# A change to a kernel

A Trainium2 kernel in raw Bass. Each change is traced through the code before it is run; then its result is given, and at the end why.

## The inputs

From the reference program:

~~~python
kernel_name = 'mk_adaln_d2_jaxref_r8_ef5b47'
~~~

The reference program's inputs, by name, type and shape:

~~~text
L0_attn_x: float32 [4, 512, 128]
L0_attn_W_q: float32 [128, 128]
L0_attn_W_dkv: float32 [128, 32]
L0_attn_W_uk: float32 [32, 128]
L0_attn_W_uv: float32 [32, 128]
L0_attn_W_o: float32 [128, 128]
L0_attn_ln_gamma: float32 [32]
L0_attn_ln_beta: float32 [32]
L0_ffn_Wr: float32 [128, 8]
L0_ffn_br: float32 [8]
L0_ffn_W1: float32 [8, 128, 256]
L0_ffn_b1: float32 [8, 256]
L0_ffn_W2: float32 [8, 256, 128]
L0_ffn_b2: float32 [8, 128]
L0_c: float32 [4, 128]
L0_wmod: float32 [128, 768]
L1_attn_w_attn: float32 [384, 128]
L1_attn_b_attn: float32 [384]
L1_attn_la_attn: float32 [32, 128]
L1_attn_lb_attn: float32 [384, 32]
L1_attn_w_proj: float32 [128, 128]
L1_attn_b_proj: float32 [128]
L1_attn_la_proj: float32 [32, 128]
L1_attn_lb_proj: float32 [128, 32]
L1_ffn_Wr: float32 [128, 8]
L1_ffn_W1: float32 [8, 128, 512]
L1_ffn_b1: float32 [8, 512]
L1_ffn_W2: float32 [8, 512, 128]
L1_ffn_b2: float32 [8, 128]
L1_c: float32 [4, 128]
L1_wmod: float32 [128, 768]
~~~

## The kernel

This version passes the check below. Parts that the changes do not touch are left out, as marked.

~~~python
from contextlib import ExitStack
import numpy as np
import concourse.bass as bass
from concourse import mybir
ALU = mybir.AluOpType
ACT = mybir.ActivationFunctionType
AX = mybir.AxisListType.X
F32 = mybir.dt.float32
BF16 = mybir.dt.bfloat16
U32 = mybir.dt.uint32
LAYERS = 2
B, T, C = 4, 512, 128
P = 128
NI = T // P
# ... lines 15 to 17 left out
NG = NH // GH
STEPS = B * NG
LAT = 32
RANK = 32
NE = 8
FC = (2, 4)
CAPACITY = int(T / NE * 1.25)
EPS = 1e-5
SCALE = 1.0 / float(np.sqrt(HD))
MASKED = -1e30
ROW = C + 4
TOKEN2, WEIGHT, FIRST = C, C + 1, C + 3
SLOTS = NE * B * CAPACITY
EMPTY = 8192.0
VW = HD + 1
VROW = NH * VW + 32 - VW
Q_PARTS = (0, 1, 0, 1, 0, 2)
K_PARTS = (0, 1, 1, 0, 2, 0)
MAX_ROW = HD * len(Q_PARTS)
HALF = 64
ROWS = MAX_ROW + 3 + NI
P_SLOTS = 20
# ... lines 40 to 45 stand in the diff
Y0_RING = 4
TURN = (0, 1, 4, 2, 5, 3, 6, 7)
NC0 = len(TURN)
def couple_tiles(c):
    return tuple(t for t in (2 * c, 2 * c + 1) if t < TILES)
HIDDEN0 = [sum(2 * len(couple_tiles(c)) for c in TURN[:m + 1]) for m in range(NC0)]
ST_UNITS = 10
COUPLES = (((0, 0, 0),), ((0, 1, 0), (0, 3, 384)), ((1, 0, 0),), ((1, 1, 0), (1, 3, 384)),
           ((0, 2, 0), (1, 2, 256)))
WHERE = {(2 * pr + v, j): (2 * k + v, c0) for k, jobs in enumerate(COUPLES) for pr, j, c0 in jobs for v in range(2)}
PACKS = dict(
    first=(("cT", LAYERS * B, P), ("ident", P, P), ("wmod_first", 2 * C, P)),
# ... lines 58 to 60 left out
    rest=(("wqkv", 3 * C, P), ("la_attn", C, RANK), ("lb_attn", 3 * C, RANK), ("la_proj", C, RANK),
          ("lb_proj", C, RANK), ("bqk", 2, P), ("bv", C, P), ("bproj", C, 1), ("wo", LAYERS * C, P),
          ("wr", LAYERS * NE, P), ("br", NE, P), ("b1_0", NE * FC[0], P), ("b1_1", NE * FC[1], P),
          ("b2_0", C, NE), ("b2_1", NE, P), ("iota8", NE, P), ("iota_s", CAPACITY, P)))
def build(nc, a, out):
    with ExitStack() as ctx:
        def sb(name, shape, dt=F32):
            return ctx.enter_context(nc.sbuf_tensor(name, shape, dt))
        def sem(name):
            return ctx.enter_context(nc.semaphore(name))
# ... lines 71 to 81 left out
        cT, ident, identb = loaded["cT"], loaded["ident"], loaded["identb"]
        mask_q, mask_k = loaded["mask_q"], loaded["mask_k"]
        before, ones = loaded["before"], loaded["ones"]
# ... lines 85 to 90 left out
        wo, wr = (loaded[n].rearrange("p (l c) -> p l c", l=LAYERS) for n in ("wo", "wr"))
        br, iota8, iota_s = loaded["br"], loaded["iota8"], loaded["iota_s"]
        b1 = [loaded[f"b1_{L}"].rearrange("p (e f) -> p e f", e=NE) for L in range(LAYERS)]
# ... lines 94 to 98 left out
        silu = sb("silu", [P, 3, LAYERS * B])
        modT = sb("modT", [P, LAYERS, 6, B])
        gates = sb("gates", [P, LAYERS * B, 2, C])
# ... lines 102 to 126 left out
        pw = sb("pw", [P, P_SLOTS, T])
        wmod = pw[:, 0:3,:].rearrange("p a n -> p (a n)").rearrange("p (l n) -> p l n", l=LAYERS)
# ... lines 129 to 132 left out
        gsign = sb("gsign", [P, LAYERS, 2, B])
        gsize = sb("gsize", [P, LAYERS, 2, B])
# ... lines 135 to 152 left out
        fetched = arrived[0:CAPACITY,:].rearrange("p (e c) -> p e c", e=NE)
# ... lines 154 to 163 left out
        is_first = sb("is_first", [CAPACITY, NE])
        home_f = sb("home_f", [CAPACITY, NE])
        home = sb("home", [CAPACITY, B, NE], U32)
        slot_w = sb("slot_w", [CAPACITY, NE, B])
        bufT = sb("bufT", [P, NE, B, CAPACITY])
# ... lines 169 to 174 left out
        most = max(len(group) for group in GROUPS) * CAPACITY
# ... lines 176 to 181 left out
        pvb = ctx.enter_context(nc.psum_tensor("pvb", [P, 512], F32))
# ... lines 183 to 189 left out
        ld_x = [sem(f"ld_x{b}") for b in range(B)]
        ld = {pack: sem(f"ld_{pack}") for pack in PACKS}
        ld_mod, ld_moe, copied = sem("ld_mod"), sem("ld_moe"), sem("copied")
        ld_exp = [sem(f"ld_exp{e}") for e in range(NE)]
        tail_q, tail_k = sem("tail_q"), sem("tail_k")
        far_ready, far_loaded, wide_ready = sem("far_ready"), sem("far_loaded"), sem("wide_ready")
        pool_init = sem("pool_init")
        act_silu, dve_silu, setup = sem("act_silu"), sem("dve_silu"), sem("setup")
        factored, factors, updated = sem("factored"), sem("factors"), sem("updated")
        pair_full = sem("pair_full")
        bank_full = sem("bank_full")
        ln_stat, ln_mv, ln_ve, ln_rstd = sem("ln_stat"), sem("ln_mv"), sem("ln_ve"), sem("ln_rstd")
        lat_stat, lat_mv, lat_ve, lat_rstd = sem("lat_stat"), sem("lat_mv"), sem("lat_ve"), sem("lat_rstd")
        lat_copied = sem("lat_copied")
        ln_xn, h_ready, latn_ready, latT_ready = sem("ln_xn"), sem("h_ready"), sem("latn_ready"), sem("latT_ready")
        rotated, biased, split, v_ready = sem("rotated"), sem("biased"), [sem(f"split_{n}") for n in "qk"], sem("v_ready")
        scr_done = [[sem(f"scr_{n}{b}") for b in range(B)] for n in "qk"]
        op_loaded = [[sem(f"op_loaded{i}_{g}") for g in range(NG)] for i in range(2)]
        reduced, msplit, m_copied = sem("reduced"), sem("msplit"), sem("m_copied")
        m_out, m_in = [sem(f"m_out{g}") for g in range(NG)], [sem(f"m_in{g}") for g in range(NG)]
        weights, pv_done, pv_copied = sem("weights"), sem("pv_done"), sem("pv_copied")
        o_step, oT_ready, gated, x_done = sem("o_step"), sem("oT_ready"), sem("gated"), sem("x_done")
        logits_read, route_step, exp_in, exp_out = sem("logits_read"), sem("route_step"), sem("exp_in"), sem("exp_out")
        tables_ready, counted, slots_ready, rest_ready = sem("tables_ready"), sem("counted"), sem("slots_ready"), sem("rest_ready")
        scattered0, row_in0 = [sem(f"scattered0_{b}") for b in range(B)], [sem(f"row_in0_{h}") for h in range(2)]
        blank_slots0, ld_b2, rest_in = sem("blank_slots0"), sem("ld_b2"), [sem(f"rest_in{n}") for n in range(W_RING)]
        xT_ready, hidden0, y0_ready = sem("xT_ready"), sem("hidden0"), sem("y0_ready")
        y0_stored, back0_in = [sem(f"y0_stored{n}") for n in range(Y0_RING)], [sem(f"back0_in{b}") for b in range(B)]
        weighed, summed0 = sem("weighed"), sem("summed0")
        chosen, pos_ready, rows_ready = sem("chosen"), sem("pos_ready"), sem("rows_ready")
        blanks, blank_slots, blank_tokens = sem("blanks"), sem("blank_slots"), sem("blank_tokens")
        tokens_read, tokens_ready = sem("tokens_read"), sem("tokens_ready")
# ... lines 222 to 227 stand in the diff
        FIRST_MOD = [(0, 0), (0, 1)]
        OTHER_MOD = [(L, j) for L in range(LAYERS) for j in range(6) if (L, j) not in FIRST_MOD]
        w1_0 = w1[:].rearrange("p (e n) -> p e n", e=NE)
        w2_0 = w2[:].rearrange("p (e k n) -> p e k n", e=NE, k=FC[0])
        w1_1 = [w1[:].rearrange("p (e n) -> p e n", e=W_SLOTS)[:, e] for e in range(W_SLOTS)] + \
               [pw[:, 10 + 2 * e,:] for e in range(NE - W_SLOTS)]
        w2_1 = [w2[:].rearrange("p (e k n) -> p e k n", e=W_SLOTS, k=FC[1])[:, e] for e in range(W_SLOTS)] + \
               [pw[:, 11 + 2 * e,:].rearrange("p (k n) -> p k n", k=FC[1]) for e in range(NE - W_SLOTS)]
        def columns(g):
# ... lines 237 to 242 stand in the diff
        def y_count(b, c):
            return NC0 * b + TURN.index(c) + 1
        def rest_count(b, j):
            n = j % W_RING
            return 64 * (b * len(range(n, REST, W_RING)) + j // W_RING + 1)
        def weights_of(tile):
            if tile < NE:
# ... lines 250 to 255 stand in the diff
        def _(sp):
            xv = a["L0_attn_x"].rearrange("b (i p) c -> b p i c", p=P)
            def load(pack):
                sp.dma_start(packs[pack][:], a[pack]).then_inc(ld[pack], 16)
            load("first")
            sp.dma_start(x[:, 0:NI,:], xv[0]).then_inc(ld_x[0], 16)
            load("latent")
# ... lines 263 to 274 left out
            for far, op in ((far_q, qop), (far_k, kop)):
                for par in range(2):
                    rows = slice(par * HALF + MAX_ROW + 3, par * HALF + ROWS)
                    for i in range(2):
                        sp.dma_start(op[rows, i], far[:].unsqueeze(1).to_broadcast([NI, NH // 2, T]))\
# ... lines 280 to 292 left out
            def operands(L, b, g):
# ... lines 294 to 298 left out
                gs = L * STEPS + b * NG + g
                if gs >= 2 * NG:
                    sp.wait_ge(pv_done, gs - 2 * NG + 1)
# ... lines 302 to 310 left out
            def load_moe():
# ... lines 312 to 315 left out
                sp.dma_start(b2_all[:], a["rest"][0:NE, at:at + C].unsqueeze(0).to_broadcast([P, NE, C])).then_inc(ld_b2, 16)
                sp.wait_ge(blanks, 2)
                sp.dma_start(slot_rows0.rearrange("(r p) c -> p r c", p=P),
                             blank[:, 1, 0:C].unsqueeze(1).to_broadcast([P, TILES, C])).then_inc(blank_slots0, 16)
                sp.dma_start(slot_rows.rearrange("(r p) c -> p r c", p=P),
                             blank[:, 0,:].unsqueeze(1).to_broadcast([P, SLOTS // P, ROW])).then_inc(blank_slots, 16)
                sp.dma_start(token_rows.rearrange("(r p) c -> p r c", p=P),
                             blank[:, 1, 0:C].unsqueeze(1).to_broadcast([P, 2 * NT, C])).then_inc(blank_tokens, 16)
            def rest_weights(b, j):
# ... lines 325 to 338 left out
                sp.dma_start(b2_rest[:, n,:], a["rest"][bass.DynSlice(e, 1), at:at + C].to_broadcast([P, C]))\
# ... lines 340 to 357 left out
            def late_experts():
                sp.wait_ge(pv_done, LAYERS * STEPS)
                for e in range(W_SLOTS, NE):
                    load_expert(e)
            def fetch(b):
                sp.wait_ge(scattered[b], 16 * 2 * NI)
                if b:
                    sp.wait_ge(buf_ready, 2 * b)
                    sp.wait_ge(slot_w_ready, b)
                else:
# ... lines 368 to 373 stand in the diff
                    sp.dma_start(back[:, b].rearrange("p i k c -> p i (k c)"),
                                 token_rows.rearrange("(b i p k) c -> b p i (k c)", b=B, i=NI, k=2)[b]).then_inc(back_in[b], 16)
            def store(b):
                ov = out.rearrange("b (i p) c -> b p i c", p=P)
                sp.wait_ge(x_done, RESIDUAL[1, 1, b] + 1)
                sp.dma_start(ov[b], x[:, b * NI:(b + 1) * NI,:]).then_inc(stored, 16)
            work = dict(split_part=split_part, operands=operands, load_rest=load_rest, load_moe=load_moe,
                        rest_weights=rest_weights, fetch0=fetch0, store0=store0, early_experts=early_experts,
                        late_experts=late_experts, fetch=fetch, bring=bring, store=store)
# ... lines 383 to 387 left out
        def _(pool):
# ... lines 389 to 432 left out
            def scatter(b, i, k):
# ... lines 434 to 437 left out
                    pool.wait_ge(rows_ready, b + 1)
                t = b * NI + i
                pool.indirect_dma_start(out=slot_rows, out_offset=bass.IndirectOffsetOnAxis(slot_at[:, k, t:t + 1], 0),
                                        in_=routed[:, t,:], in_offset=None, bounds_check=SLOTS - 1,
                                        oob_is_err=False).then_inc(scattered[b], 16)
            def expert_home(g, e):
                n = g * NE + e
# ... lines 445 to 451 stand in the diff
                                            bounds_check=2 * B * T - 1, oob_is_err=False).then_inc(homed[n % Y_BUFFERS], 16)
            def stat(L, half, b):
                n = STAT[L, half, b]
                pool.wait_ge(ln_mv, NI * (n + 1))
                nc.gpsimd.tensor_scalar(ve[:, b,:], mv[:, b,:, 1], EPS, None, ALU.add).then_inc(ln_ve, 1)
                pool.wait_ge(ln_ve, n + 1)
                nc.gpsimd.tensor_tensor(rstd[:, b,:], ve[:, b,:], negh[:], ALU.pow).then_inc(ln_rstd, 1)
            def lat(b):
                pool.wait_ge(lat_mv, NI * (b + 1))
                nc.gpsimd.tensor_scalar(lve[:], lmv[:,:, 1], EPS, None, ALU.add).then_inc(lat_ve, 1)
                pool.wait_ge(lat_ve, b + 1)
                nc.gpsimd.tensor_tensor(lrstd[:], lve[:], negh[:], ALU.pow).then_inc(lat_rstd, 1)
            def max_turn(L, s):
                b, g = divmod(s, NG)
                gs = L * STEPS + s
                pool.wait_ge(m_copied, gs + 1)
                pool.dma_start(scr_m[b, g], mT[:, s % 2,:]).then_inc(m_out[g], 16)
            def max_rows(L, s):
                b, g = divmod(s, NG)
# ... lines 471 to 487 left out
            work = dict(far_rows=far_rows, clear=clear, stat=stat, lat=lat, max_turn=max_turn, split_part=split_part,
                        max_rows=max_rows, scatter0=scatter0, gather0=gather0, scatter=scatter,
                        expert_home=expert_home)
# ... lines 491 to 494 left out
        def _(act):
# ... lines 496 to 512 left out
            def gate_factors(L, half):
                src = next_bank()
                nc.scalar.activation(gates[:, L * B:(L + 1) * B, half,:],
# ... lines 516 to 542 left out
            def scores_k(L, s, k):
                gs = L * STEPS + s
                for v in range(2):
                    src = next_bank()
                    if k == v == 0 and gs >= 2:
                        act.wait_ge(pv_done, gs - 1)
                    nc.scalar.activation(pw[:, (s % 2) * ST_UNITS + 2 * k + v,:], src[:], ACT.Exp, scale=SCALE)\
                        .then_inc(weights, 1)
            def max_turn(L, s):
                src = next_bank()
                gs = L * STEPS + s
# ... lines 554 to 561 left out
            def weigh_copy(L, s):
                gs = L * STEPS + s
                act.wait_ge(pv_done, gs + 1)
                if gs >= 2:
                    act.wait_ge(o_step, 2 * (gs - 1))
                nc.scalar.activation(oT4[:, gs % 2,:], pvb[:], ACT.Copy).then_inc(pv_copied, 1)
# ... lines 568 to 596 left out
            def dispatch(b, k):
# ... lines 598 to 604 left out
            def expert_hidden(g, e):
# ... lines 606 to 609 left out
            def expert_out(g, e):
# ... lines 611 to 620 left out
        def _(pe):
            mm = nc.tensor.matmul
# ... lines 623 to 627 left out
            def next_pair(*reader):
                n = np_[0] % 2
                np_[0] += 1
                if pair_read[n]:
                    pe.wait_ge(*pair_read[n])
                pair_read[n] = reader
                return pair[n]
# ... lines 635 to 674 left out
            def low_rank():
# ... lines 676 to 678 left out
                mm(u[:, 1, 0:C], la_proj[:], lb_proj[:], start=True, stop=True).then_inc(pair_full, 1)
# ... lines 680 to 758 left out
            def max_turn(L, s):
                dst = next_bank(m_copied, L * STEPS + s + 1)
                pe.wait_ge(msplit, 4 * (L * STEPS + s + 1))
# ... lines 762 to 785 left out
            def weigh(L, s, j):
                b, g = divmod(s, NG)
                gs = L * STEPS + s
                if j == 0:
                    if g == 0:
                        pe.wait_ge(v_ready, NI * (L * B + b + 1))
                    if gs >= 1:
                        pe.wait_ge(pv_copied, gs)
# ... lines 794 to 799 left out
                if j == NI - 1:
                    last.then_inc(pv_done, 1)
            def normalise(L, s):
                gs = L * STEPS + s
                u = next_pair(o_step, 2 * (gs + 1))
                pe.wait_ge(pv_copied, gs + 1)
                for i in range(NI):
                    last = nc.tensor.transpose(u[:, 0, i * P:(i + 1) * P], oT4[:, gs % 2, i * P:(i + 1) * P],
                                               ident[:])
                last.then_inc(pair_full, 1)
            def out_turn(L, b):
                dst = next_bank(oT_ready, L * B + b + 1)
                pe.wait_ge(o_step, 2 * (L * STEPS + (b + 1) * NG))
                for i in range(NI):
                    last = nc.tensor.transpose(dst[:, i * P:(i + 1) * P], o_nat[:, b % 2, i,:], ident[:])
                last.then_inc(bank_full, 1)
            def project(L, b):
                u = next_pair(gated, RESIDUAL[L, 0, b] + 1)
                pe.wait_ge(oT_ready, L * B + b + 1)
                if L == 1:
                    mm(u[:, 0,:].rearrange("p (i c) -> p i c", i=NI), onesf[:], bproj[:].unsqueeze(1).to_broadcast([1, NI, C]),
                       start=True, stop=False)
                for i in range(NI):
                    last = mm(u[:, 0, i * C:(i + 1) * C], oT[:, i * P:(i + 1) * P], wo[:, L,:], start=(L == 0),
                              stop=(L == 0 or i == NI - 1))
                last.then_inc(pair_full, 1)
            def logits(L, b):
                if L * B + b == 0:
                    pe.wait_ge(ld["rest"], 16)
                u = next_pair(logits_read, L * B + b + 1)
                pe.wait_ge(h_ready, TURNED[L, 1, b] + 1)
                for i in range(NI):
                    last = mm(u[:, 0, i * NE:(i + 1) * NE], hT[:, b * T + i * P:b * T + (i + 1) * P], wr[:, L,:],
                              start=True, stop=True)
                last.then_inc(pair_full, 1)
            def ranks(u, b):
                for i in range(NI):
                    dst = u[:, 0, i * NE:(i + 1) * NE]
                    last = mm(dst, before[:], sel[:, b * NI + i,:], start=True, stop=(i == 0))
                    for k in range(i):
                        last = mm(dst, ones[:], sel[:, b * NI + k,:], start=False, stop=(k == i - 1))
                return last
            def position(b):
                u = next_pair(pos_ready, b + 1)
                pe.wait_ge(chosen, B + b + 1)
                ranks(u, b).then_inc(pair_full, 1)
            def place0(b):
                u = next_pair(counted, 2 * (b + 1))
                pe.wait_ge(chosen, b + 1)
                ranks(u, b)
                for k in range(NI):
                    last = mm(u[:, 0, NI * NE:(NI + 1) * NE], ones[:], sel[:, b * NI + k,:], start=(k == 0), stop=(k == NI - 1))
                last.then_inc(pair_full, 1)
            def dispatch0(b, q):
                dst = next_bank(xT_ready, 4 * b + q + 1)
                pe.wait_ge(row_in0[q // 2], 16 * (b + 1))
                for nth, tile in enumerate(range(4 * q, min(4 * q + 4, TILES))):
                    last = nc.tensor.transpose(dst[:, nth * P:(nth + 1) * P], fetched0[:, tile % NE,:], ident[:])
                last.then_inc(bank_full, 1)
            def hidden0_of(b, c):
# ... lines 860 to 864 left out
                for nth, tile in enumerate(couple_tiles(c)):
                    if tile >= NE:
                        pe.wait_ge(rest_in[(tile - NE) % W_RING], rest_count(b, tile - NE))
                    for f in range(FC[0]):
                        at = (nth * FC[0] + f) * P
                        last = mm(dst[:, at:at + P], weights_of(tile)[0][:, f * P:(f + 1) * P],
                                  xT[:, (tile % 4) * P:(tile % 4 + 1) * P], start=True, stop=True)
                last.then_inc(bank_full, 1)
            def outputs0(b, c):
                u = next_pair(y0_ready, y_count(b, c))
                pe.wait_ge(hidden0, hidden_count(b, c))
                r = TURN.index(c) % 2
                for nth, tile in enumerate(couple_tiles(c)):
                    for f in range(FC[0]):
                        last = mm(u[:, 0, nth * C:(nth + 1) * C], hid0[:, r, nth, f], weights_of(tile)[1][:, f,:],
                                  start=(f == 0), stop=(f == FC[0] - 1))
                last.then_inc(pair_full, 1)
            def tokens():
                u = next_pair(tokens_read, 1)
                pe.wait_ge(ld["bits"], 16)
                mm(u[:, 0, 0:NT], before[:], ones[:, 0:NT], start=True, stop=True).then_inc(pair_full, 1)
            def dispatch(b, k):
                dst = next_bank(buf_ready, 2 * b + k + 1)
                if k == 0:
                    pe.wait_ge(row_in, 16 * (b + 1))
                for j in range(4):
                    last = nc.tensor.transpose(dst[:, j * CAPACITY:(j + 1) * CAPACITY], fetched[:, 4 * k + j, 0:C],
                                               ident[0:CAPACITY, 0:CAPACITY])
                last.then_inc(bank_full, 1)
            def expert_hidden(g, e):
                n = g * NE + e
                pe.wait_ge(ld_exp[e], 32)
                if e == 0:
                    pe.wait_ge(buf_ready, 2 * (GROUPS[g][-1] + 1))
                rhs = bufT[:, e, GROUPS[g][0]:GROUPS[g][-1] + 1].rearrange("p b n -> p (b n)")
                for f in range(FC[1]):
                    dst = next_bank(hidden1, FC[1] * n + f + 1)
                    mm(dst[:, 0:columns(g)], w1_1[e][:, f * P:(f + 1) * P], rhs,
                       start=True, stop=True).then_inc(bank_full, 1)
            def expert_out(g, e):
                n = g * NE + e
                dst = next_bank(yT_ready, n + 1)
                pe.wait_ge(hidden1, FC[1] * (n + 1))
                for f in range(FC[1]):
                    last = mm(dst[:, 0:columns(g)], w2_1[e][:, f,:], hid1[e % 2][:, f, 0:columns(g)],
                              start=(f == 0), stop=(f == FC[1] - 1))
# ... lines 911 to 928 stand in the diff
        @block.vector
        def _(v):
            V = nc.vector
            npair = [0]
            def next_pair():
                n = npair[0]
                npair[0] += 1
                v.wait_ge(pair_full, n + 1)
                return pair[n % 2]
            def tiles_of(b):
                return slice(b * NI, (b + 1) * NI)
            def silus():
                v.wait_ge(act_silu, 1)
                V.tensor_scalar(silu[:, 1,:], silu[:, 0,:], 1.0, None, ALU.add).then_inc(dve_silu, 1)
# ... lines 943 to 945 left out
                V.tensor_tensor(silu[:, 2,:], cT[:], silu[:, 0,:], ALU.mult).then_inc(dve_silu, 1)
            def modulation(which):
                u = next_pair()
# ... lines 949 to 952 left out
                if which == 0:
                    v.wait_ge(copied, 1)
                    V.tensor_scalar(modT[:, 0, 1,:], modT[:, 0, 1,:], 1.0, None, ALU.add).then_inc(setup, 1)
                else:
                    v.wait_ge(copied, 3)
                    V.tensor_scalar(modT[:, 0, 4,:], modT[:, 0, 4,:], 1.0, None, ALU.add).then_inc(setup, 1)
                    V.tensor_scalar(modT[:, 1, 1::3,:], modT[:, 1, 1::3,:], 1.0, None, ALU.add).then_inc(setup, 1)
                    g, sign, size = modT[:,:, 2::3,:], gsign[:], gsize[:]
                    V.tensor_scalar(sign, g, 0.0, 2.0, ALU.is_ge, ALU.mult).then_inc(factored, 1)
                    v.wait_ge(factored, 1)
                    V.scalar_tensor_tensor(out=size, in0=sign, scalar=-1.0, in1=g,
                                           op0=ALU.add, op1=ALU.mult).then_inc(factored, 1)
# ... lines 965 to 967 left out
                    V.scalar_tensor_tensor(out=g, in0=sign, scalar=-1.0, in1=size,
                                           op0=ALU.add, op1=ALU.mult).then_inc(factored, 1)
# ... lines 970 to 974 left out
            def low_rank():
                u = next_pair()
                v.wait_ge(ld["rest"], 16)
                V.scalar_tensor_tensor(out=wqkv[:], in0=u[:, 0, 0:3 * C], scalar=0.5, in1=wqkv[:],
                                       op0=ALU.mult, op1=ALU.add).then_inc(updated, 1)
                V.scalar_tensor_tensor(out=wo[:, 1,:], in0=u[:, 1, 0:C], scalar=0.5, in1=wo[:, 1,:],
                                       op0=ALU.mult, op1=ALU.add).then_inc(updated, 1)
            def stat(L, half, b):
# ... lines 983 to 985 left out
                else:
                    before_it = (L, 0, b) if half else (L - 1, 1, b)
                    v.wait_ge(x_done, RESIDUAL[before_it] + 1)
                    v.wait_ge(ln_xn, NI * (NORM[before_it] + 1))
# ... lines 990 to 994 left out
            def norm(L, half, b):
# ... lines 996 to 998 left out
                for i in range(NI):
                    t = b * NI + i
                    V.tensor_scalar(xn[:, t,:], x[:, t,:], mv[:, b, i, 0:1], rstd[:, b, i:i + 1],
                                    ALU.subtract, ALU.mult).then_inc(ln_xn, 1)
            def lat(b):
                u = next_pair()
# ... lines 1005 to 1014 left out
            def lat_norm(b):
# ... lines 1016 to 1019 left out
                for i in range(NI):
                    V.tensor_scalar(latn[:, i,:], latc[:, i,:], lmv[:, i, 0:1], lrstd[:, i:i + 1],
                                    ALU.subtract, ALU.mult).then_inc(latn_ready, 1)
# ... lines 1023 to 1032 left out
            def rotate(b, n):
                u = next_pair()
# ... lines 1035 to 1039 left out
                V.tensor_tensor(full[:, n,:], u[:, 0,:], cosT[:], ALU.mult).then_inc(rotated, 1)
                V.tensor_tensor(rot[:, n,:], u[:, 1,:], sinT[:], ALU.mult).then_inc(rotated, 1)
                v.wait_ge(rotated, done + 2)
                V.tensor_tensor(full[:, n,:], full[:, n,:], rot[:, n,:], ALU.add).then_inc(rotated, 1)
# ... lines 1044 to 1087 left out
            def normalise(L, s):
# ... lines 1089 to 1097 left out
                V.tensor_tensor(dst, uv[:,:,:, 0:HD], rec[:].unsqueeze(3).to_broadcast([P, NI, GH, HD]),
                                ALU.mult).then_inc(o_step, 1)
            def residual(src, L, half, b):
# ... lines 1101 to 1104 left out
                if n > 1:
                    v.wait_ge(x_done, n - 1)
                V.tensor_tensor(upd[:], src, gb, ALU.mult).then_inc(gated, 1)
                v.wait_ge(gated, n)
                xb = x[:, tiles_of(b),:]
                V.tensor_tensor(xb, xb, upd[:], ALU.add).then_inc(x_done, 1)
# ... lines 1111 to 1159 left out
            def gates_of(L, b):
                ts = tiles_of(b)
                for k in range(2):
                    r(V.tensor_tensor(oh[:, k, ts], iota8[:].unsqueeze(1).to_broadcast([P, NI, NE]),
                                      bc(topf[:, ts, k]), ALU.is_equal))
                V.tensor_tensor(sel[:, ts], oh[:, 0, ts], oh[:, 1, ts], ALU.add).then_inc(chosen, 1)
            def tables():
                v.wait_ge(ld["rest"], 16)
                V.tensor_scalar(limits[:], iota8[:, 0:3], 1.0, float(P), ALU.add, ALU.mult).then_inc(tables_ready, 1)
                V.tensor_tensor(upto[:], iota8[:].unsqueeze(2).to_broadcast([P, NE, NE]),
                                iota8[:].unsqueeze(1).to_broadcast([P, NE, NE]), ALU.is_ge).then_inc(tables_ready, 1)
                V.tensor_scalar(rest_at[:], iota8[:], -float(P), float((NE - 1) * P), ALU.mult, ALU.add)\
                    .then_inc(tables_ready, 1)
            def place0(b):
                ts = tiles_of(b)
                u = next_pair()
# ... lines 1176 to 1180 left out
                V.tensor_tensor(picked[:], oh[:,:, ts],
                                u[:, 0, 0:NI * NE].rearrange("p (t e) -> p t e", e=NE).unsqueeze(1).to_broadcast([P, 2, NI, NE]),
                                ALU.mult).then_inc(counted, 1)
                V.tensor_tensor(above[:], u[:, 0, NI * NE:(NI + 1) * NE].unsqueeze(1).to_broadcast([P, 3, NE]),
                                limits[:].unsqueeze(2).to_broadcast([P, 3, NE]), ALU.is_gt).then_inc(counted, 1)
                v.wait_ge(counted, 2 * (b + 1))
                V.tensor_reduce(pos[:], picked[:], AX, ALU.add).then_inc(route_step, 1)
                nroute[0] += 1
                r(V.tensor_reduce(more[:], above[:].rearrange("p m e -> p e m"), AX, ALU.add))
                r(V.tensor_tensor(summing[:], upto[:], more[:].unsqueeze(1).to_broadcast([P, NE, NE]), ALU.mult))
                r(V.tensor_reduce(last_of[:], summing[:], AX, ALU.add))
                V.tensor_tensor(passed[:], last_of[:].unsqueeze(1).to_broadcast([P, REST, NE]),
                                iota8[:, 0:REST].unsqueeze(2).to_broadcast([P, REST, NE]), ALU.is_le).then_inc(route_step, 1)
                nroute[0] += 1
                r(V.tensor_tensor(more[:], last_of[:], more[:], ALU.subtract))
                V.tensor_reduce(rest_e[:], passed[:], AX, ALU.add).then_inc(route_step, 1)
                nroute[0] += 1
                r(V.scalar_tensor_tensor(out=jump[:], in0=more[:], scalar=float(P), in1=rest_at[:], op0=ALU.mult, op1=ALU.add))
                V.tensor_scalar(rest_of[:, b,:], rest_e[:], float(NE - 1), None, ALU.min).then_inc(rest_ready, 1)
                r(V.tensor_tensor(picked[:], oh[:,:, ts], jump[:].unsqueeze(1).unsqueeze(1).to_broadcast([P, 2, NI, NE]), ALU.mult))
                V.tensor_scalar(over[:], pos[:], P - 0.5, None, ALU.is_gt).then_inc(route_step, 1)
                nroute[0] += 1
                r(V.tensor_reduce(jumped[:], picked[:], AX, ALU.add))
                V.scalar_tensor_tensor(out=place[:], in0=topf[:, ts].rearrange("p t k -> p k t"), scalar=float(P),
                                       in1=pos[:], op0=ALU.mult, op1=ALU.add).then_inc(route_step, 1)
                nroute[0] += 1
                r(V.tensor_tensor(over[:], over[:], jumped[:], ALU.mult))
                V.tensor_tensor(slot0_at[:,:, ts], place[:], over[:], ALU.add).then_inc(slots_ready, 1)
            def tokens():
                u = next_pair()
                v.wait_ge(ld["rest"], 16)
                V.scalar_tensor_tensor(out=token[:], in0=iota_s[:, 0:NT], scalar=float(P), in1=u[:, 0, 0:NT],
                                       op0=ALU.mult, op1=ALU.add).then_inc(tokens_read, 1)
                v.wait_ge(tokens_read, 1)
                V.tensor_scalar(routed[:,:, TOKEN2], token[:], 2.0, None, ALU.mult).then_inc(tokens_ready, 1)
            def position(b):
                ts = tiles_of(b)
                u = next_pair()
# ... lines 1219 to 1221 left out
                V.tensor_tensor(picked[:], oh[:,:, ts],
                                u[:, 0, 0:NI * NE].rearrange("p (t e) -> p t e", e=NE).unsqueeze(1).to_broadcast([P, 2, NI, NE]),
                                ALU.mult).then_inc(pos_ready, 1)
# ... lines 1225 to 1228 left out
                r(V.tensor_reduce(pos[:], picked[:], AX, ALU.add))
                V.tensor_scalar(over[:], pos[:], CAPACITY - 0.5, EMPTY, ALU.is_gt, ALU.mult).then_inc(route_step, 1)
                nroute[0] += 1
                r(V.scalar_tensor_tensor(out=place[:], in0=topf[:, ts].rearrange("p t k -> p k t"), scalar=float(B * CAPACITY),
                                         in1=pos[:], op0=ALU.mult, op1=ALU.add))
                v.wait_ge(tokens_ready, 1)
                V.scalar_tensor_tensor(out=slot_at[:,:, ts], in0=place[:], scalar=float(b * CAPACITY), in1=over[:],
                                       op0=ALU.add, op1=ALU.add).then_inc(rows_ready, 1)
            def outputs0(b, c):
                m, tiles = b * NC0 + TURN.index(c), couple_tiles(c)
                u = next_pair()
# ... lines 1240 to 1248 left out
                V.tensor_tensor(y0[m % Y0_RING][:, 0:len(tiles)], u[:, 0, 0:len(tiles) * C].rearrange("p (t c) -> p t c", c=C), bias,
                                ALU.add).then_inc(y0_ready, 1)
            def combine0(b):
# ... lines 1252 to 1254 left out
                for k in range(2):
                    V.tensor_tensor(rows[k], rows[k], wk[:, 2 + k, ts].unsqueeze(2).to_broadcast([P, NI, C]), ALU.mult)\
                        .then_inc(weighed, 1)
                v.wait_ge(weighed, 2 * (b + 1))
                V.tensor_tensor(rows[0], rows[0], rows[1], ALU.add).then_inc(summed0, 1)
                v.wait_ge(summed0, b + 1)
                residual(rows[0], 0, 1, b)
            def slot_weights(b):
                v.wait_ge(row_in, 16 * (b + 1))
                r(V.tensor_tensor(is_first[:], fetched[:,:, FIRST], iota8[0:CAPACITY,:], ALU.is_equal))
                r(V.scalar_tensor_tensor(out=home_f[:], in0=is_first[:], scalar=-1.0, in1=fetched[:,:, TOKEN2],
                                         op0=ALU.mult, op1=ALU.add))
                r(V.tensor_scalar(home[:, b,:], home_f[:], 1.0, None, ALU.add))
                r(V.tensor_tensor(home_f[:], fetched[:,:, WEIGHT], fetched[:,:, WEIGHT + 1], ALU.subtract))
                r(V.tensor_tensor(home_f[:], home_f[:], is_first[:], ALU.mult))
                V.tensor_tensor(slot_w[:,:, b], home_f[:], fetched[:,:, WEIGHT + 1], ALU.add).then_inc(slot_w_ready, 1)
            def expert_turn(g, e):
                n, nb = g * NE + e, len(GROUPS[g])
# ... lines 1273 to 1287 stand in the diff
                v.wait_ge(summed, b + 1)
                V.tensor_tensor(xb, xb, upd[:], ALU.add).then_inc(x_done, 1)
            work = dict(silus=silus, modulation=modulation, widen=widen,
                        low_rank=low_rank, stat=stat, norm=norm, lat=lat, rotate_q=rotate_q, lat_norm=lat_norm,
# ... lines 1292 to 1298 stand in the diff
def with_extras(base, extras):
    out, k = [], 0
    for n, stage in enumerate(base):
        out.append(stage)
        upto = len(extras) * (n + 1) // len(base)
        out += extras[k:upto]
        k = upto
    return out
SPACE = ("space",)
def norm_stages(L, half, b):
    return [("stat", L, half, b), SPACE, ("norm", L, half, b), SPACE, ("turn", L, half, b)]
def split_stages(L, b, n):
    return [("split_part", L, b, n, k) for k in range(4)]
def input_stages(L, b):
# ... lines 1313 to 1317 left out
    return [("bias_qk", b)] + [stage for two in zip(queries, keys) for stage in two] + [("values", L, b)]
def routing_stages(L, b):
    out = [("out_turn", L, b), ("project", L, b)] + norm_stages(L, 1, b) + \
        [SPACE, ("logits", L, b), SPACE, ("route_exp", L, b), ("route", L, b), ("gates", L, b), SPACE, SPACE, SPACE]
    return out + ([("place0", b)] if L == 0 else [("position", b)])
def by_tokens(name, b):
    return [(name, b, i, k) for i in range(NI) for k in range(2)]
def first_experts(b):
    def turned(q):
        return [("dispatch0", b, q)]
    def hidden(c):
        return [("hidden0", b, c)]
    def outputs(c):
        out = [("outputs0", b, c), ("store0", b, c)]
        if c >= NE // 2:
            out += [("rest_weights", b, t - NE + W_RING) for t in couple_tiles(c) if t + W_RING < TILES]
        return out
    assert TURN == (0, 1, 4, 2, 5, 3, 6, 7)
    return [turned(0), turned(1) + [("fetch0", b, 1)] + hidden(0), hidden(1) + outputs(0), outputs(1) + turned(2), hidden(4),
            hidden(2) + outputs(4), hidden(5) + outputs(2), hidden(3) + outputs(5), outputs(3) + turned(3), hidden(6),
            hidden(7) + outputs(6), outputs(7)]
# ... lines 1339 to 1342 left out
def when(gs):
    return UNITS * gs + (GAP if gs >= STEPS else 0)
def behind(gs):
    return UNITS * (gs + 1) + (GAP if gs >= STEPS else 0)
# ... lines 1347 to 1350 left out
def flatten(groups):
    return [stage for group in groups for stage in group]
def spread_groups(more, first, end, groups):
    n = end - first
    for k in range(n):
        more.setdefault(first + k, []).extend(flatten(groups[len(groups) * k // n:len(groups) * (k + 1) // n]))
def attention_plan():
    plan = {}
    def put(unit, *stage):
        plan.setdefault(unit, []).append(stage)
    for gs in range(LAYERS * STEPS):
        for u in range(UNITS):
            put(when(gs) + u, "scores_k", *divmod(gs, STEPS), u)
    for gs in range(LAYERS * STEPS):
        if gs >= LEAD:
            for u in range(UNITS):
                put(when(gs) - UNITS * LEAD + u, "scores_q", *divmod(gs, STEPS), u)
    for gs in range(LAYERS * STEPS):
        for u in range(NI):
            put(behind(gs) + u, "weigh", *divmod(gs, STEPS), u)
        put(behind(gs) + UNITS - 1, "weigh_copy", *divmod(gs, STEPS))
        put(behind(gs) + UNITS + 1, "normalise", *divmod(gs, STEPS))
    for gs in range(LEAD - 1, LAYERS * STEPS):
        turned = when(gs) - UNITS * (LEAD - 1) + TURN_AT
        put(turned, "max_turn", *divmod(gs, STEPS))
        put(turned + 1, "max_rows", *divmod(gs, STEPS))
    return plan
def order():
# ... lines 1379 to 1388 left out
    out += [("modulation", 1)] + with_extras(first, two[3:] + [("operands", 0, 1, g) for g in range(NG)] + [("load_moe",)] +
                                             [("tokens",)] + [stage for both in zip(n[2], n[3]) for stage in both if stage != SPACE])
    more = {}
    spread(more, 0, 13, input_stages(0, 2))
    spread(more, 13, 18, [("gate_factors", L, half) for L in range(LAYERS) for half in range(2)] + [("low_rank",), ("tables",)])
    spread(more, 20, 35, input_stages(0, 3))
    for b in range(B):
        done = behind(b * NG + NG - 1) + UNITS + 2
        spread(more, done, done + 9, routing_stages(0, b))
        spread(more, done + 10, done + 16, by_tokens("scatter0", b))
        spread(more, done + 16, done + 17, [("rest_weights", b, j) for j in range(W_RING)] + [("fetch0", b, 0)])
        spread_groups(more, done + 23, done + 35, first_experts(b))
        spread(more, done + 36, done + 41, by_tokens("gather0", b))
        spread(more, done + 44, done + 55, [("combine0", b)] + norm_stages(1, 0, b) + input_stages(1, b))
    for L in range(LAYERS):
        for b in range(B):
            if L * B + b < 2:
                continue
            loaded = 14 if b == 2 else 36
            if L == 1:
                loaded = behind(b * NG + NG - 1) + UNITS + 2 + 55
            for g in range(NG):
                at = max(loaded + g // 2, behind(L * STEPS + (b - 2) * NG + g) + UNITS - 1)
# ... lines 1412 to 1423 stand in the diff
        spread(more, done + 10, done + 14, by_tokens("scatter", b))
        spread(more, done + 16, done + 17, [("fetch", b)])
        if b < B - 2:
            spread(more, done + 22, done + 23, [("dispatch", b, 0), ("dispatch", b, 1), ("slot_weights", b)])
    plan = attention_plan()
    last = max(plan)
    spread(more, last - 1, last, [("late_experts",)])
    for unit in range(last + 1):
# ... lines 1432 to 1444 stand in the diff
RESIDUAL_OF = dict(project=lambda L, b: (L, 0, b), combine0=lambda b: (0, 1, b), finish=lambda b: (1, 1, b))
RESIDUAL = {at: n for n, at in enumerate(RESIDUAL_OF[name](*at) for name, *at in ORDER if name in RESIDUAL_OF)}
def kernel(**inputs):
    import ml_dtypes
    import concourse.bacc as bacc
    from concourse.bass_utils import run_bass_kernel_spmd
    f32, bf = np.float32, ml_dtypes.bfloat16
# ... lines 1452 to 1468 left out
    for L in range(LAYERS):
        items[f"b1_{L}"] = ins[f"L{L}_ffn_b1"].reshape(NE, FC[L], P).transpose(2, 0, 1).reshape(P, NE * FC[L])
    row, col = np.arange(P)[:, None], np.arange(P)[None,:]
    items["ident"] = np.eye(P, dtype=f32)
# ... lines 1473 to 1477 left out
    items["iota8"] = np.repeat(np.arange(NE, dtype=f32)[None], P, 0)
    items["iota_s"] = np.repeat(np.arange(CAPACITY, dtype=f32)[None], P, 0)
# ... lines 1480 to 1503 left out
~~~

## The check

Each version is built for the chip and then run in the instruction-level simulator with its race detector on. The run must end, and the outputs must be finite and agree with the reference within bounds. A version can fail by a data race, a semaphore race, a deadlock, NaN or inf, wrong values, a read of memory that it has not written, or a refusal by the build. The simulator fills memory that was never written with NaN and refuses most reads of bytes that still belong to an earlier tile.

## Change 1, to the kernel above

~~~diff
--- before.py
+++ after.py
@@ -40,6 +40,8 @@
 W_SLOTS = 4
 GROUPS = ((0, 1, 2), (3,))
 Y_BUFFERS = 4
+SENT = len(GROUPS) - 1
+LAST = B - 1
 REST = NE - 1
 TILES = NE + REST
 W_RING = 4
@@ -222,6 +224,7 @@
         scattered, row_in = [sem(f"scattered{b}") for b in range(B)], sem("row_in")
         buf_ready, slot_w_ready = sem("buf_ready"), sem("slot_w_ready")
         hidden1, yT_ready, y_ready = sem("hidden1"), sem("yT_ready"), sem("y_ready")
+        last_slots, takes_ready, rejoined = sem("last_slots"), sem("takes_ready"), sem("rejoined")
         homed = [sem(f"homed{k}") for k in range(Y_BUFFERS)]
         back_in, summed, stored = [sem(f"back_in{b}") for b in range(B)], sem("summed"), sem("stored")
         REDUCTIONS = (1, 3, 4, 6, 7)
@@ -237,6 +240,8 @@
             return len(GROUPS[g]) * CAPACITY
         def homes(n):
             return sum(16 * len(GROUPS[m // NE]) for m in range(n % Y_BUFFERS, n + 1, Y_BUFFERS))
+        def y_ops(n):
+            return 2 * min(n, SENT * NE) + max(n - SENT * NE, 0)
         starts = {name: sum(n for _, n, _ in PACKS["rest"][:k]) for k, (name, _, _) in enumerate(PACKS["rest"])}
         def hidden_count(b, c):
             return HIDDEN0[-1] * b + HIDDEN0[TURN.index(c)]
@@ -250,6 +255,8 @@
                 return w1_0[:, tile], w2_0[:, tile]
             both = w_rest[:, (tile - NE) % W_RING]
             return both[:, 0:FC[0] * P], both[:, FC[0] * P:].rearrange("p (k n) -> p k n", k=FC[0])
+        takes = pw[0:CAPACITY, 0:NE,:]
+        iota_t = pw[0:CAPACITY, NE,:]
         y_rows = [t[0:CAPACITY, k,:] for t in (full, rot) for k in range(2)]
         block = ctx.enter_context(nc.Block())
         @block.sync
@@ -368,6 +375,7 @@
                     sp.wait_ge(xT_ready, 4 * B)
                 sp.dma_start(fetched, slot_rows.rearrange("(e b n) c -> b n e c", e=NE, b=B)[b]).then_inc(row_in, 16)
             def bring(g):
+                assert g < SENT
                 for n in range(g * NE + NE - Y_BUFFERS, (g + 1) * NE):
                     sp.wait_ge(homed[n % Y_BUFFERS], homes(n))
                 for b in GROUPS[g]:
@@ -445,7 +453,7 @@
                 if n == 0:
                     pool.wait_ge(blank_tokens, 16)
                 pool.wait_ge(slot_w_ready, GROUPS[g][-1] + 1)
-                pool.wait_ge(y_ready, 2 * (n + 1))
+                pool.wait_ge(y_ready, y_ops(n + 1))
                 for nth, b in enumerate(GROUPS[g]):
                     pool.indirect_dma_start(out=token_rows, out_offset=bass.IndirectOffsetOnAxis(home[:, b, e:e + 1], 0),
                                             in_=y_rows[n % Y_BUFFERS][:, nth * C:(nth + 1) * C], in_offset=None,
@@ -911,18 +919,30 @@
                 last.then_inc(bank_full, 1)
             def expert_turn(g, e):
                 n = g * NE + e
-                u = next_pair(y_ready, 2 * n + 1)
+                u = next_pair(y_ready, y_ops(n) + 1)
                 pe.wait_ge(yT_ready, n + 1)
                 for nth in range(len(GROUPS[g])):
                     last = nc.tensor.transpose(u[0:CAPACITY, 0, nth * C:(nth + 1) * C],
                                                yT1[:, e % 2, nth * CAPACITY:(nth + 1) * CAPACITY], ident[:])
                 last.then_inc(pair_full, 1)
+            def hold_x():
+                pe.wait_ge(x_done, RESIDUAL[1, 0, LAST] + 1)
+                pe.wait_ge(pv_copied, LAYERS * STEPS)
+                mm(pvb[:], ident[:], x[:, LAST * NI:,:].rearrange("p i c -> p (i c)"), start=True, stop=False)
+            def rejoin(e):
+                n = SENT * NE + e
+                pe.wait_ge(takes_ready, e + 1)
+                pe.wait_ge(y_ready, y_ops(n + 1))
+                for i in range(NI):
+                    last = mm(pvb[:, i * C:(i + 1) * C], takes[:, e, i * P:(i + 1) * P], y_rows[n % Y_BUFFERS][:, 0:C],
+                              start=False, stop=(e == NE - 1 and i == NI - 1))
+                last.then_inc(rejoined, 1)
             work = dict(modulation=modulation, gate_factors=gate_factors, low_rank=low_rank, turn=turn, lat=lat,
                         rotate_q=rotate_q, lat_turn=lat_turn, rotate_k=rotate_k, bias_qk=bias_qk, values=values,
                         scores_q=scores_q, max_turn=max_turn, scores_k=scores_k, weigh=weigh, normalise=normalise,
                         out_turn=out_turn, project=project, logits=logits, position=position, place0=place0,
                         dispatch0=dispatch0, hidden0=hidden0_of, outputs0=outputs0, tokens=tokens, dispatch=dispatch,
-                        expert_hidden=expert_hidden, expert_out=expert_out, expert_turn=expert_turn)
+                        expert_hidden=expert_hidden, expert_out=expert_out, expert_turn=expert_turn, hold_x=hold_x, rejoin=rejoin)
             for name, *at in ORDER:
                 if name in work:
                     work[name](*at)
@@ -1273,15 +1293,41 @@
                 u = next_pair()
                 v.wait_ge(slot_w_ready, GROUPS[g][-1] + 1)
                 if n >= Y_BUFFERS:
-                    v.wait_ge(homed[n % Y_BUFFERS], homes(n - Y_BUFFERS))
+                    before_it = n - Y_BUFFERS
+                    if before_it < SENT * NE:
+                        v.wait_ge(homed[n % Y_BUFFERS], homes(before_it))
+                    else:
+                        v.wait_ge(rejoined, before_it - SENT * NE + 1)
+                if g == SENT:
+                    V.scalar_tensor_tensor(out=y_rows[n % Y_BUFFERS][:, 0:C], in0=u[0:CAPACITY, 0, 0:C],
+                                           scalar=slot_w[:, e, LAST:LAST + 1], in1=gates[0:CAPACITY, B + LAST, 1,:],
+                                           op0=ALU.mult, op1=ALU.mult).then_inc(y_ready, 1)
+                    return
                 bs = slice(GROUPS[g][0], GROUPS[g][-1] + 1)
                 y = y_rows[n % Y_BUFFERS][:, 0:nb * C].rearrange("p (b c) -> p b c", b=nb)
                 V.tensor_tensor(y, u[0:CAPACITY, 0, 0:nb * C].rearrange("p (b c) -> p b c", b=nb),
                                 slot_w[:, e, bs].unsqueeze(2).to_broadcast([CAPACITY, nb, C]), ALU.mult).then_inc(y_ready, 1)
                 v.wait_ge(y_ready, 2 * n + 1)
                 V.tensor_tensor(y, y, gates[0:CAPACITY, B:2 * B, 1,:][:, bs], ALU.mult).then_inc(y_ready, 1)
+            def token_row():
+                v.wait_ge(pv_done, LAYERS * STEPS)
+                V.scalar_tensor_tensor(out=iota_t.rearrange("p (a n) -> p a n", a=NE), scalar=float(T // NE),
+                                       in0=iota8[0:CAPACITY].unsqueeze(2).to_broadcast([CAPACITY, NE, T // NE]),
+                                       in1=iota_s[0:CAPACITY, 0:T // NE].unsqueeze(1).to_broadcast([CAPACITY, NE, T // NE]),
+                                       op0=ALU.mult, op1=ALU.add).then_inc(last_slots, 1)
+            def last_tokens():
+                v.wait_ge(row_in, 16 * B)
+                V.tensor_scalar(home_f[:], fetched[:,:, TOKEN2], 0.5, float(-LAST * T), ALU.mult, ALU.add).then_inc(last_slots, 1)
+            def take(e):
+                v.wait_ge(last_slots, 2)
+                V.tensor_scalar(takes[:, e,:], iota_t, home_f[:, e:e + 1], None, ALU.is_equal).then_inc(takes_ready, 1)
             def finish(b):
                 xb = x[:, tiles_of(b),:]
+                if b == LAST:
+                    v.wait_ge(rejoined, NE)
+                    v.wait_ge(x_done, RESIDUAL[1, 1, b])
+                    V.tensor_copy(xb.rearrange("p i c -> p (i c)"), pvb[:]).then_inc(x_done, 1)
+                    return
                 v.wait_ge(back_in[b], 16)
                 v.wait_ge(x_done, RESIDUAL[1, 1, b])
                 V.tensor_tensor(upd[:], back[:, b,:, 0,:], back[:, b,:, 1,:], ALU.add).then_inc(summed, 1)
@@ -1292,7 +1338,8 @@
                         rotate_k=rotate_k, split_part=split_part, values=values, scores_q=scores_q, normalise=normalise,
                         project=project, logits=logits, route=route, gates=gates_of,
                         tables=tables, place0=place0, position=position, outputs0=outputs0, combine0=combine0, tokens=tokens, slot_weights=slot_weights,
-                        expert_turn=expert_turn, finish=finish)
+                        expert_turn=expert_turn, finish=finish,
+                        token_row=token_row, last_tokens=last_tokens, take=take)
             for name, *at in ORDER:
                 if name in work:
                     work[name](*at)
@@ -1412,12 +1459,14 @@
                 spread(more, at, at + 1, [("operands", L, b, g)])
     end = behind(STEPS - 1) + UNITS + 2 + 36
     spread(more, end, end + 1, [("early_experts",)])
-    every = [(g, e) for g in range(len(GROUPS)) for e in range(NE)]
-    experts = [[("expert_hidden", *every[0])]]
-    for n in range(len(every) + 1):
-        experts.append(([("expert_hidden", *every[n + 1])] if n + 1 < len(every) and every[n + 1] != (1, 0) else []) +
-                       ([("expert_out", *every[n])] if n < len(every) else []) +
-                       ([("expert_turn", *every[n - 1]), ("expert_home", *every[n - 1])] if n else []))
+    def hidden(n):
+        return [("expert_hidden", *divmod(n, NE))]
+    def outputs(n):
+        return [("expert_out", *divmod(n, NE))]
+    def sent(n):
+        return [("expert_turn", *divmod(n, NE)), ("expert_home", *divmod(n, NE))]
+    def kept(e):
+        return [("expert_turn", SENT, e), ("take", e)]
     for b in range(B - 1):
         done = behind(STEPS + b * NG + NG - 1) + UNITS + 2
         spread(more, done, done + 9, routing_stages(1, b))
@@ -1432,13 +1481,19 @@
         out += plan.get(unit, []) + more.pop(unit, [])
     out += flatten(more[unit] for unit in sorted(more))
     three = [stage for stage in routing_stages(1, B - 1) if stage != SPACE]
-    out += three[:4] + [("dispatch", B - 2, 0), ("dispatch", B - 2, 1), ("slot_weights", B - 2)] + three[4:5] + experts[0] + three[5:6] + \
-        experts[1] + three[6:9] + [("expert_turn", *every[0]), ("expert_home", *every[0])] + three[9:] + \
-        by_tokens("scatter", B - 1) + [("fetch", B - 1)] + experts[2][:2] + flatten(experts[3:NE + 1])
-    out += [("dispatch", B - 1, 0), ("dispatch", B - 1, 1), ("slot_weights", B - 1), ("expert_hidden", 1, 0)]
-    out += flatten(experts[NE + 1:NE + 2]) + [("bring", 0)] + flatten(experts[NE + 2:])
-    out += [stage for b in GROUPS[0] for stage in (("finish", b), ("store", b))] + [("bring", 1)]
-    return [stage for stage in out + [("finish", B - 1), ("store", B - 1)] if stage != SPACE]
+    out += three[:4] + [("dispatch", B - 2, 0), ("dispatch", B - 2, 1), ("slot_weights", B - 2)] + three[4:5] + hidden(0) + \
+        three[5:6] + hidden(1) + outputs(0) + three[6:9] + sent(0) + three[9:] + by_tokens("scatter", B - 1) + \
+        [("fetch", B - 1), ("token_row",)] + hidden(2) + outputs(1)
+    begun = 2
+    for n in range(begun, NE + 1):
+        out += (hidden(n + 1) if n + 1 < NE else []) + (outputs(n) if n < NE else []) + sent(n - 1)
+    out += [("dispatch", LAST, 0), ("dispatch", LAST, 1), ("hold_x",), ("slot_weights", LAST), ("last_tokens",)] + hidden(NE)
+    for e in range(NE + 2):
+        out += (hidden(NE + e + 1) if e + 1 < NE else []) + (outputs(NE + e) if e < NE else []) + \
+            (kept(e - 1) if 0 < e <= NE else []) + ([("rejoin", e - 2)] if e > 1 else [])
+    out += [("finish", LAST), ("store", LAST), ("bring", 0)]
+    out += [stage for b in GROUPS[0] for stage in (("finish", b), ("store", b))]
+    return [stage for stage in out if stage != SPACE]
 ORDER = order()
 STAT, NORM, TURNED = ({tuple(at): n for n, at in enumerate(at for name, *at in ORDER if name == stage)}
                       for stage in ("stat", "norm", "turn"))
~~~

### Trace

1. The hunks, in order.
 - Constants: SENT = 1, LAST = 3.
 - Semaphores `last_slots`, `takes_ready`, `rejoined`.
 - `y_ops(n)`, a count for `y_ready`.
 - Views `takes` (pw slots 0..7, 80 partitions) and `iota_t` (pw slot 8).
 - `bring`: an assert.
 - `expert_home`: its y_ready wait.
 - PE: the `expert_turn` reader, new `hold_x` and `rejoin`, both into `pvb`.
 - Vector: a branch in `expert_turn`, new `token_row`, `last_tokens`, `take`, a branch in `finish`.
 - Order: group 1 is no longer scattered and brought back; finish(3) and store(3) precede bring(0).

2. `y_ready` counts. `y_ops` gives 2n up to n = 8, then 16 + (n - 8). Group 0 increments twice per expert, group 1 once: totals 16 and 24. PE's reader for n = 0 is 1, for n = 8 is 17, for n = 15 is 24. Each is the operation that reads that pair. Pool for n = 7 waits 16, and group 0's inner wait `2 * n + 1` still fits.
 ACT's expert_out lines are left out. Does yT1 reuse need an ACT wait on y_ready? PE runs out(n) after turn(n - 2) in the new loops too, and the Trainium skill says matmuls complete in program order. So bank_full of out(n) already covers the old transposes.

3. y_rows reuse. n = 8 takes buffer 0, before_it = 4, and waits `homed[0]` at homes(4) = 48 + 48 = 96, which experts 0 and 4 of group 0 supply. n = 11 waits homes(7) on buffer 3. n = 12 has before_it = 8 and waits rejoined 1; n = 15 waits rejoined 4. rejoin(0) stands two trips after out(8), kept(4) three trips later still. rejoin(0) needs takes_ready 1 and y_ready 17, both given by kept(0) one trip earlier. No cycle. Removing group 1's homed increments strands nobody printed: bring(1) is gone and bring(0) asks for n = 4..7 only.

4. Trips of the new loop: e = 0 gives hidden(9), out(8); e = 1 gives hidden(10), out(9), kept(0); e = 2 adds rejoin(0); e = 8 gives kept(7), rejoin(6); e = 9 gives rejoin(7). Every expert appears once. hid1[e % 2] is safe because hidden(n) follows out(n - 2) on PE. The pair sequence is shared by PE and Vector, and neither new PE function takes a pair.

5. pw aliasing. Attention fills slots through `(s % 2) * ST_UNITS + 2 * k + v`, so slots 0..9 and 10..19. Can `token_row` overwrite weights still being read? It waits `pv_done` at LAYERS * STEPS, so PE has read all of them, and the Exp writes came before those reads. Late experts land in pw[10..17], disjoint from slots 0..8. Apart from the printed `wmod` on slots 0..2, which attention already overwrites, any other alias of pw would sit in left-out lines; bring(0) now follows the last rejoin through store(3), so it could not hurt there.

6. token_row's shapes: iota8 [80, 8, 64], iota_s columns 0..63 of 80, out [80, 8, 64]; value 64a + n, thus 0..511. Both inputs are SBUF starting at partition 0.

7. last_tokens: 0.5 * TOKEN2 - 1536. `routed[:,:, TOKEN2]` is 2 * token, so batch 3 gives 0..511 exactly. An unused slot holds the blank row, whose filling is left out; its scatter address was meant to miss the bound 2 * B * T - 1 = 4095, and an EMPTY of 8192 would give 2560, matching no column.
 Is the rewrite of home_f ordered? In slot_weights the last op reads home_f and increments only slot_w_ready; last_tokens follows on Vector with only `v.wait_ge(row_in, 16 * B)` between. This is write-after-read on one engine. Elsewhere `residual` waits `x_done` before it rewrites upd, so the case deserves care. The skill's warning and measurement concern read-after-write staleness. It describes the Vector queue as strict FIFO, with the next op starting when the pipe empties unless it is not held. Here each op streams in order: the earlier op's 8 elements per partition enter ahead of the later op's results leaving. The skill does not say how a detector treats this pair, so a small doubt remains. The preceding writes to home_f are completed through `r(...)`, whose body is left out.

8. take: `v.wait_ge(last_slots, 2)` covers both iota_t and home_f before they are read. tensor_scalar with a [80, 1] fp32 pointer is legal. takes[e] is [80 slots, 512 tokens] with one 1 per filled slot.

9. expert_turn for group 1: u [80, 128] in PSUM is the only PSUM tensor, slot_w[:, e, 3:4] the scalar, gates[0:80, 7, 1] the other tensor. It computes u * weight * gate, what the two old operations did. slot_w was awaited with slot_w_ready 4.

10. hold_x: ident [128, 128] against x tiles 12..15 as [128, 512] fp32, one full bank. It waits x_done through project(1, 3), and pv_copied at LAYERS * STEPS, so ACT has read pvb for the last time. start=True sets the bits of all 512 columns in all quadrants. rejoin uses K = 80, M = 128, N = 128 with start=False, so it adds. Does a whole-bank start followed by slice accumulation break a group rule? `project` at L = 1 has the same flag pattern, but the reason it works is that every slice's bits are set by the first matmul and no start=True intervenes in pvb.

11. finish(3): waits rejoined 8, set by the last matmul, so PE no longer touches pvb and hold_x has read x. The copy replaces x by x + the sum of updates. The bank is not contended. A token with two experts gets both additions.

12. x_done numbering: RESIDUAL is recomputed from ORDER, so finish(3) precedes finish(0), (1), (2). Each waits the previous count and adds one. `summed` is still incremented for b = 0, 1, 2 in order, matching b + 1. store(3) waits its own count. SP then does bring(0), which depends on Pool alone, and finish(0) follows on Vector; no loop arises.

13. Weighing: no certain fault on any engine. Space does not grow. The riskiest access is last_tokens' rewrite of home_f with no semaphore after its last reader; in-order streaming on Vector closes it physically. The next riskiest is the reuse of pw, closed by `v.wait_ge(pv_done, LAYERS * STEPS)`. The forecast is a pass, with a data race the leading alternative.

Verdict before the run: it passes the check (chance of passing: 77 in 100).

### Result

The version failed with a data race.

~~~text
RaceCondition: Single-core race (core 0)
WRITE(home_f) without proper synchronization with prior op READ(home_f) which is DVE instruction #1103, but this WRITE is only synchronized with DVE instructions through #1102.
Prior Instruction I-11518 : DVE TensorTensor wait:S[route_step]>=208 out=[dt.float32@slot_w_set+3:[[32, 80], [4, 8]]] in=[dt.float32@home_f_set:[[8, 80], [1, 8]], dt.float32@arrived_set+130:[[1056, 80], [132, 8]]] op=AluOpType.add  update:S[slot_w_ready]++1
Current Instruction I-11520 : DVE TensorScalarPtr wait:S[row_in]>=64 out=[dt.float32@home_f_set:[[8, 80], [1, 8]]] in=[dt.float32@arrived_set+128:[[1056, 80], [132, 8]], 0.5, -1536] op0=AluOpType.mult reverse0=False op1=AluOpType.add reverse1=False apply_transpose=False is_tensor_scalar_addr=False is_scalar_tensor_tensor=False is_tensor_tensor_scan=False negate_second_output=False  update:S[last_slots]++1
~~~

## Trying a fix

Step 7 names the pair but wrongly closes it: READ(home_f) is #1103, I-11518, the last operation of `slot_weights(3)`; WRITE(home_f) is I-11520 in `last_tokens`, synchronized only through #1102 by `route_step>=208`. The write needs `slot_w_ready` at B, the reader's fourth increment. No other new Vector rewrite printed lacks its wait.

~~~diff
--- before.py
+++ after.py
@@ -1317,4 +1317,5 @@
                                        op0=ALU.mult, op1=ALU.add).then_inc(last_slots, 1)
             def last_tokens():
+                v.wait_ge(slot_w_ready, B)
                 v.wait_ge(row_in, 16 * B)
                 V.tensor_scalar(home_f[:], fetched[:,:, TOKEN2], 0.5, float(-LAST * T), ALU.mult, ALU.add).then_inc(last_slots, 1)
~~~

`slot_weights` runs once for each of the four batches before `last_tokens`, so `slot_w_ready` reaches B without depending on anything later, and the wait covers the last reader of `home_f`. It adds no storage and no increment. The remaining risk is a second fault hidden behind this one: the later `rejoin` accumulation in `pvb`, or a count in a left-out line that still assumes two `y_ready` increments per expert. A pass is likelier. Chance of passing: 84 in 100.

The patched version passed the check.

The run confirms that waiting for `slot_w_ready` at B cures the reported race and that the check finds no second fault behind it; the patched version was not run on a chip. The write now follows its reader's completion. The change otherwise stays whole. `slot_weights(3)` already waits for the same `row_in` count, so the older wait in `last_tokens` was redundant before the patch as well.

## Why change 1 failed

The deciding rule comes from the message: a Vector write needs a wait, direct or through a chain, that covers the completion of an earlier Vector read of the same bytes, or an explicit drain between the two. Before the change, the next `slot_weights` waited for `row_in`, whose `fetch` had waited for the previous batch's `slot_w_ready`. `last_tokens` rewrites within one batch, outside that chain. The Trainium skill's Vector engine page measures stale same-engine read-after-write and calls DRAIN no visibility fence; harm on a chip from this write-after-read is unclear.

The trace in hindsight. Step 7 answered the pair with "each op streams in order", leaving only "a small doubt". That argues about how two operations overlap on the engine; the detector asks for a wait on the reader's completion.

The printed code held the answer. `residual` waits on `x_done` before it rewrites `upd`, which step 7 noticed and then set aside. `fetch` waits for `slot_w_ready` at `b`, so the last `row_in` increment carries 3 of the 4 `slot_w_ready` increments. Step 7 never traced what `row_in` covers.

Step 13 repeated the error with "in-order streaming on Vector closes it physically", although it ranked this access as riskiest and named a data race as the alternative. Among the deciding steps, the counts in steps 2 and 3, such as `homes(4)` at 96 and the `y_ready` totals of 16 and 24, hold, and the patched version passes with them unchanged.

To carry over. When a new Vector instruction overwrites a scratch buffer that an earlier Vector instruction reads, check that some wait, directly or through a chain, covers that reader's completion, tracing which earlier increments each awaited semaphore carries along; queue order did not satisfy this checker.
